# A change to a kernel

A Trainium2 kernel in raw Bass. Each change is traced through the code before it is run; then its result is given, and at the end why.

## The inputs

From the reference program:

~~~python
kernel_name = 'mk_gps_d1_gnn_r8_44b1e4'
~~~

The reference program's inputs, by name, type and shape:

~~~text
x: float32 [1250, 512]
src: int32 [40000]
dst: int32 [40000]
edge_attr_20: float32 [40000, 20]
edge_attr_3: float32 [40000, 3]
edge_weight: float32 [40000]
L0_gnn_W_in2f_s: float32 [128, 128]
L0_gnn_W_in2f_v: float32 [128, 128]
L0_gnn_Wf1: float32 [20, 128]
L0_gnn_bf1: float32 [128]
L0_gnn_Wf2: float32 [128, 768]
L0_gnn_bf2: float32 [768]
L0_gnn_W1_s: float32 [256, 128]
L0_gnn_W1_v: float32 [256, 128]
L0_gnn_W2_s: float32 [128, 128]
L0_gnn_W2_v: float32 [128, 128]
L0_mix_Wq: float32 [512, 512]
L0_mix_Wk: float32 [512, 512]
L0_mix_Wv: float32 [512, 512]
L0_mix_Wo: float32 [512, 512]
L0_mix_bo: float32 [512]
L0_ffn_Ins_tk: float32 [1, 16, 512]
L0_ffn_gate_w: float32 [512, 8]
L0_ffn_expert_w: float32 [8, 512, 512]
L0_ffn_expert_b: float32 [8, 512]
L0_ffn_gamma_w: float32 [8, 512]
L0_ffn_beta_w: float32 [8, 512, 512]
L0_ffn_rmod_w: float32 [512, 8]
~~~

## The kernel

This version passes the check below. Parts that the changes do not touch are left out, as marked.

~~~python
from contextlib import ExitStack
import numpy as np
import concourse.bass as bass
from concourse import mybir
F32 = mybir.dt.float32
F32R = mybir.dt.float32r
BF16 = mybir.dt.bfloat16
I32 = mybir.dt.int32
ALU = mybir.AluOpType
ACT = mybir.ActivationFunctionType
AX_X = mybir.AxisListType.X
ds = bass.ds
P = 128
GROUP = 512
TPG = 2
PPG = GROUP // (TPG * P)
UNROLL = 8
STEP = 4
RING = 4
LAG = 7
EPS = 1e-5
def upto(i, per, j):
    return i * per + (j + 1)
def real(count):
    return not isinstance(count, int) or count >= 1
def gps_layer(nc, x, src, dst, edge_attr_20, edge_attr_3, edge_weight, W_in2f_s, W_in2f_v, Wf1, bf1, Wf2, bf2,
              W1_s, W1_v, W2_s, W2_v, Wq, Wk, Wv, Wo, bo, Ins_tk, gate_w, expert_w, expert_b, gamma_w, beta_w,
              rmod_w, out):
    N, D = x.shape
    E, R = edge_attr_20.shape
    C = W_in2f_s.shape[0]
    KD = D // P
    NB = 10
    NT = N // NB
    HEADS, DH = 8, 64
    X8, OUT = expert_w.shape[0], expert_w.shape[2]
    NI = Ins_tk.shape[1]
    GROUPS = (E + NB * (GROUP - 1)) // GROUP
    GROUPS = -(-GROUPS // (UNROLL // PPG)) * (UNROLL // PPG)
    PAIRS = GROUPS * PPG
    NCOL = PAIRS * TPG
    FULL = E // P
    REM = E - FULL * P
    RC1 = FULL + 1
    SPARE = NCOL - FULL
    REC = 4 * C + 8
    COLS = RING * STEP
    FITER = -(-RC1 // COLS)
    LOOPED = FITER * COLS
    MITER = PAIRS // UNROLL
    GPB = UNROLL // PPG
    STEPS = RING * FITER
    MSG = 8 * C
    Y0 = float(1.0 / np.sqrt(4.0 * np.pi))
    assert NB * NT == N and NT <= P and C == P and RC1 <= LOOPED <= NCOL and REM % 32 == 0 and OUT == D
    rec_dram = nc.dram_tensor("edge_records", [NCOL * P, REC], F32, kind="Internal").ap()
    tab_dram = nc.dram_tensor("node_table", [N, 4 * C], F32, kind="Internal").ap()
    ctx = ExitStack()
    with ctx:
        def sb(name, shape, dt=F32):
            return ctx.enter_context(nc.sbuf_tensor(name, shape, dt))
        def sem(name):
            return ctx.enter_context(nc.semaphore(name))
        def sems(name, n):
            return [sem(f"{name}{k}") for k in range(n)]
        PS = ctx.enter_context(nc.psum_tensor("PS", [P, 8, 512], F32))
        X = sb("X", [P, NB, D])
        ident = sb("ident", [P, P])
        iota_f = sb("iota_f", [P, P])
        ones = sb("ones", [P, 320])
# ... lines 71 to 103 left out
        WE_SLOTS = 3
        r2_words = 16384
        r2_base = nc.sbuf_base
        R2 = sb("R2", [P, r2_words])
        at = [0]
        def r2(words):
            a = at[0]
            at[0] += words
            assert at[0] <= r2_words
            return R2[:, a:a + words]
        Fe = r2(LOOPED * R).rearrange("p (c r) -> p c r", r=R)
# ... lines 115 to 120 left out
        assert REC <= 2 * RC1
        bkt = r2(RC1)
        rnk = r2(RC1)
        tA, tB = r2(RC1), r2(RC1)
        kd = r2(SPARE)
        pd = r2(SPARE)
        fT = r2(2 * 512).rearrange("p (h n) -> p h n", h=2)
        tz = r2(2 * 512).rearrange("p (h n) -> p h n", h=2)
        hT = r2(2 * 512).rearrange("p (h n) -> p h n", h=2)
        Fst = r2(2 * STEP * R).rearrange("p (h c r) -> p h c r", h=2, r=R)
        b2_rows = r2(4 * C)
        rb_words = UNROLL * TPG * REC
        RB = R2[:, r2_words - rb_words:r2_words].rearrange("p (s t r) -> p s t r", s=UNROLL, t=TPG)
        we = R2[:, 0:WE_SLOTS * KD * OUT].rearrange("p (e k n) -> p e k n", e=WE_SLOTS, k=KD)
        sums_words = 2 * 2 * 512
        SG = R2[:, r2_words - rb_words - sums_words:r2_words - rb_words].rearrange("p (s n) -> p s n", s=2)
        EARLY = (r2_words - rb_words - sums_words) // (KD * OUT)
        r1_words = 27400
        r1_base = nc.sbuf_base
        R1 = sb("R1", [P, r1_words])
        def rounded(name, word, shape, base=r1_base):
            return nc.alloc_sbuf_tensor_at(name, shape, F32R, offset=base + 4 * word)
        class Carve:
            def __init__(self, start=0):
                self.at = start
            def __call__(self, words):
                a = self.at
                self.at += words
                assert self.at <= r1_words, self.at
                return R1[:, a:a + words]
        c1 = Carve()
        wqkv = c1(3 * KD * D).rearrange("p (w k n) -> p w k n", w=3, k=KD)
        KN = c1(NB * D).rearrange("p (t n) -> p t n", t=NB)
        VN = c1(NB * D).rearrange("p (t n) -> p t n", t=NB)
        QT = c1(KD * NB * NT).rearrange("p (t k n) -> p t k n", t=NB, k=KD)
        wo = c1(KD * D).rearrange("p (k n) -> p k n", k=KD)
        c1_late = c1.at
        XN = c1(2 * D).rearrange("p (s n) -> p s n", s=2)
        XT = c1(2 * KD * NT).rearrange("p (s k n) -> p s k n", s=2, k=KD)
        TAB = c1(2 * D).rearrange("p (s n) -> p s n", s=2)
        QW = c1(D)
        wsv = c1(2 * C).rearrange("p (w n) -> p w n", w=2)
        MO = wqkv[:, 0, :, :]
# ... lines 164 to 178 left out
        ST = c2(COLS * REC).rearrange("p (s r) -> p s r", r=REC)
# ... lines 180 to 185 left out
        GB = c3(UNROLL * TPG * 4 * C).rearrange("p (s t n) -> p s t n", s=UNROLL, t=TPG)
        MB = c3(2 * TPG * 9 * C).rearrange("p (s t k n) -> p s t k n", s=2, t=TPG, k=9)
        OH = c3(UNROLL * TPG * P).rearrange("p (s t n) -> p s t n", s=UNROLL, t=TPG)
        DT = c3(2 * TPG * 3 * C).rearrange("p (s t k n) -> p s t k n", s=2, t=TPG, k=3)
        assert c3.at <= acc_at
        c4 = Carve()
        AT = c4(2 * 8 * P).rearrange("p (s k n) -> p s k n", s=2, k=8)
        S1 = c4(2 * 4 * P).rearrange("p (s k n) -> p s k n", s=2, k=4)
        sz = c4(2 * P).rearrange("p (s n) -> p s n", s=2)
        XF = c4(2 * D).rearrange("p (s n) -> p s n", s=2)
# ... lines 196 to 208 left out
        c4(4 * KD * OUT)
        assert c4.at <= acc_at
        xT_at = WE_SLOTS * KD * OUT
        assert xT_at + 2 * KD * N <= r2_words
        xT_high = rounded("xT_high", xT_at, [P, KD, N], r2_base)
        xT_low = rounded("xT_low", xT_at + KD * N, [P, KD, N], r2_base)
        wf1 = sb("wf1", [R + 1, P])
        wf2 = sb("wf2", [P, 4, C])
        b2s = sb("b2s", [3, 4, C], BF16)
        ones3 = sb("ones3", [3, P], BF16)
        rraw = KN[:, 0:2, :].rearrange("p t n -> p (t n)")[:, 0:RC1 * 3].rearrange("p (c i) -> p c i", i=3)
        ssq = KN[:, 2, 0:RC1]
        inv = KN[:, 3, 0:RC1]
# ... lines 222 to 224 left out
        b2raw = KN[0:3, 8, :]
        b2rem = KN[0:3, 9, :]
        b2p = [VN[0:3, 7 + k, 0:256].bitcast(BF16) for k in range(3)]
        consts = sem("constants_ready")
        pool_step = sem("pool_step")
        dve_step = sem("dve_step")
        act_step = sem("act_step")
        x_in = sems("x_in", 2)
        wsv_in, wqkv_in, wo_in = sem("wsv_in"), sems("wqkv_in", 3), sem("wo_in")
        bo_added = sem("bo_added")
        bo_in, ffn_small_in, w12_in = sem("bo_in"), sem("ffn_small_in"), sem("w12_in")
        edge_in, f_in, rcut_in, wf_in, b2_in = sem("edge_in"), sem("f_in"), sem("rcut_in"), sem("wf_in"), sem("b2_in")
        edge_zero = sem("edge_buffers_filled")
# ... lines 238 to 248 left out
        counts_read, places_ready = sem("counts_read"), sem("places_ready")
# ... lines 250 to 254 left out
        gamT_ready = sem("gammaT_ready")
        gam_psum = sem("gamma_psum")
        beta_in, beta_used = sems("beta_in", 4), sem("beta_used")
        router_ready = sem("router_ready")
        staged, f_staged = sem("edge_columns_staged"), sem("f_staged")
        f_used = sem("f_transposed")
        fT_ready, z_psum, h_ready = sem("fT_ready"), sem("z_psum"), sem("h_ready")
        log_stage = sem("log_stage")
        hh_ready, hl_ready = sem("h_high_ready"), sem("h_low_ready")
        wf2_h, wf2_l = sem("wf2_high_ready"), sem("wf2_low_ready")
        w_psum, w_act, w_dve = sem("filter_psum"), sem("filter_by_act"), sem("filter_by_dve")
        b2_psum, b2_ready = sem("b2_psum"), sem("b2_rows_ready")
        scattered = sems("step_scattered", RING)
# ... lines 268 to 297 left out
        XF_SPREAD = NB - 3
        def xf_bank(t):
            return 7 if t < XF_SPREAD else (0, 1, 7)[t - XF_SPREAD]
        y_banks = (3, 4, 5, 6, 0, 1, 2)
        def exists(i, c):
            return not isinstance(i, int) or RING * i + c < STEPS
        def columns_of(i, c):
            first = (i * RING + c) * STEP
            return slice(first, first + STEP) if isinstance(i, int) else ds(first, STEP)
        @block.sync
        def _(sp):
# ... lines 309 to 330 left out
            sp.wait_ge(xT_psum, NB)
            sp.dma_start(bo_b[0:NT, :], bo.rearrange("(o n) -> o n", o=1).to_broadcast([NT, D])).then_inc(bo_in, 16)
            sp.dma_start(ins_sb, Ins_tk[0]).then_inc(ffn_small_in, 16)
            sp.dma_start(gam_row, gamma_w).then_inc(ffn_small_in, 16)
# ... lines 335 to 340 left out
            for c in range(RING):
                sp.wait_ge(scattered[c], 16 * STEP * FITER)
            sp.wait_ge(empty_scattered, 16 * (NCOL - LOOPED))
            sp.wait_ge(router_ready, 1)
# ... lines 345 to 384 left out
        def _(pool):
            steps = [0]
            def step(ins):
                steps[0] += 1
                ins.then_inc(pool_step, 1)
                pool.wait_ge(pool_step, steps[0])
# ... lines 391 to 408 left out
            g.iota(iota_f[:, :], pattern=[[1, P]], base=0, channel_multiplier=0,
                   allow_small_or_imprecise_dtypes=True).then_inc(consts, 1)
            g.memset(meta[:, :, :], 0.0)
            g.memset(rcut[:, :], 0.0)
            g.memset(Fe[:, FULL:LOOPED, :], 0.0).then_inc(edge_zero, 1)
            g.memset(ones3[:, :], 1.0)
            g.affine_select(out=tie, in_=ones[:, 0:X8 * X8].rearrange("p (a b) -> p a b", b=X8), compare_op=ALU.is_gt,
                            fill=0.0, base=0, pattern=[[1, X8], [-1, X8]], channel_multiplier=0)
            g.iota(kd[:, :], pattern=[[P, SPARE]], base=-REM, channel_multiplier=1,
                   allow_small_or_imprecise_dtypes=True)
            g.iota(goff[:, :], pattern=[[1, GROUPS]], base=0, channel_multiplier=0).then_inc(consts, 1)
            pool.wait_ge(edge_zero, 2)
            g.dma_start(rcut[:, 0:FULL], edge_weight[0:P * FULL].rearrange("(p c) -> p c", p=P)).then_inc(rcut_in, 16)
            g.dma_start(rcut[0:REM, FULL:RC1], edge_weight.rearrange("(n o) -> n o", o=1)[P * FULL:E, :])\
                .then_inc(rcut_in, 16)
            g.dma_start(wf2raw, Wf2[:, 0:4 * C]).then_inc(wf_in, 16)
            g.dma_start(b2raw, bf2.rearrange("(o n) -> o n", o=1)[:, 0:4 * C].to_broadcast([3, 4 * C]))\
                .then_inc(b2_in, 16)
            g.dma_start(wf1[0:R, :], Wf1).then_inc(wf_in, 16)
            g.dma_start(wf1[R:R + 1, :], bf1.rearrange("(o n) -> o n", o=1)).then_inc(wf_in, 16)
            pool.wait_ge(b2_parts, 1)
            for k in range(3):
                g.dma_start(b2s[k:k + 1, :, :].rearrange("p k n -> p (k n)"), b2p[k][k:k + 1, :])\
                    .then_inc(b2_placed, 16)
            pool.wait_ge(v_psum, 1)
            g.dma_start(Fe[:, 0:FULL, :], edge_attr_20[0:P * FULL, :].rearrange("(p c) r -> p c r", p=P))\
                .then_inc(f_in, 16)
            g.dma_start(Fe[0:REM, FULL, :], edge_attr_20[P * FULL:E, :]).then_inc(f_in, 16)
            pool.wait_ge(xn_ready, NB)
            pool.wait_ge(bo_in, 16)
            g.tensor_tensor(X[0:NT, :, :], X[0:NT, :, :], bo_b[0:NT, :].unsqueeze(1).to_broadcast([NT, NB, D]),
                            ALU.add).then_inc(bo_added, 1)
            pool.wait_ge(places_ready, 1)
            g.memset(empty, 0.0).then_inc(empty_ready, 1)
            pool.wait_ge(empty_ready, 1)
# ... lines 444 to 453 left out
            def scatter(i):
                for j in range(COLS):
                    if j % STEP == 0:
                        pool.wait_ge(w_act, upto(i, RING, j // STEP))
                    else:
                        pool.wait_ge(w_dve, upto(i, RING * (STEP - 1), j // STEP * (STEP - 1) + j % STEP - 1))
                    pool.wait_ge(staged, upto(i, RING, j // STEP))
                    pool.sem_inc(indirect_turn, 1)
                    place = bass.IndirectOffsetOnAxis(ap=idxst[:, j:j + 1], axis=0)
                    g.indirect_dma_start(out=rec_dram, out_offset=place,
                                         in_=ST[:, j, :], in_offset=None).then_inc(scattered[j // STEP], 16)
            scatter(0)
            with pool.Fori(1, FITER) as i:
                scatter(i)
            def flush(i, q, static):
                n = i * GPB + q
                word = pool.value_load(goff[0:1, n:n + 1] if static else goff[0:1, ds(n, 1)], min_val=0,
                                       max_val=(NB - 1) * MSG)
                pool.wait_ge(sums_out, upto(i, GPB, q))
                if not static or n:
                    pool.wait_ge(flushed, n)
                dst_ap = acc[0:NT, ds(word, MSG)]
                g.tensor_tensor(dst_ap, dst_ap, SG[0:NT, q % 2, :], ALU.add).then_inc(flushed, 1)
# ... lines 477 to 513 left out
        def _(act):
# ... lines 515 to 520 left out
            def evac_xT(t):
                act.wait_ge(xT_psum, t + 1)
                if t >= 2:
                    act.wait_ge(v_psum, t - 1)
                a.activation(XT[:, t % 2, :, :].rearrange("p k n -> p (k n)"), PS[:, t % 2, 0:KD * NT], ACT.Copy)\
                    .then_inc(xT_ready, 1)
            evac_xT(0)
            for t in range(NB):
# ... lines 529 to 539 left out
                act.wait_ge(v_psum, t + 1)
                a.activation(VN[0:NT, t, :], PS[0:NT, 5, :], ACT.Copy).then_inc(v_ready, 1)
                act.wait_ge(qT_psum, t + 1)
                a.activation(QT[:, t, :, :].rearrange("p k n -> p (k n)"), PS[:, 6, 0:KD * NT], ACT.Copy)\
# ... lines 544 to 548 left out
                a.activation(ctxT[r, :, hh * DH:(hh + 1) * DH],
                             PS[r, 0, :].rearrange("p (k n) -> p k n", k=KD)[:, :, hh * DH:(hh + 1) * DH], ACT.Copy)\
                    .then_inc(ctx_ready, 1)
            for k in range(KD):
                act.wait_ge(mo_psum, k + 1)
                a.activation(MO[:, k, :], PS[:, 1 + k % 2, :], ACT.Copy).then_inc(mo_ready, 1)
            a.activation(fT[0:32, :, :].rearrange("p h n -> p (h n)"),
                         ones[0:32, 0:1].to_broadcast([32, 2 * 512]), ACT.Copy).then_inc(act_step, 1)
            act.wait_ge(act_step, 1)
            a.activation(wf2_high[:, :, :], wf2[:, :, :], ACT.Copy).then_inc(wf2_h, 1)
            act.wait_ge(b2_psum, 1)
            a.activation(b2_rows, PS[:, 3, :], ACT.Copy).then_inc(b2_ready, 1)
            def radial(i, c):
                m = i * RING + c
                act.wait_ge(f_used, m + 1)
                if real(m - 1):
                    act.wait_ge(z_psum, m - 1)
                a.activation(fT[0:R, c % 2, :], PS[0:R, 0, :], ACT.Copy).then_inc(fT_ready, 1)
            def log_part(i, c):
                m = i * RING + c
                h = c % 2
                act.wait_ge(z_psum, m + 1)
                if real(m - 1):
                    act.wait_ge(h_ready, m - 1)
                a.activation(tz[:, h, :], PS[:, 1 + h, :], ACT.Abs).then_inc(log_stage, 1)
                act.wait_ge(log_stage, m * 3 + 1)
                a.activation(tz[:, h, :], tz[:, h, :], ACT.Exp, scale=-1.0).then_inc(log_stage, 1)
                act.wait_ge(log_stage, m * 3 + 2)
                a.activation(tz[:, h, :], tz[:, h, :], ACT.Ln, bias=half[:, 0:1], scale=0.5).then_inc(log_stage, 1)
            def high(i, c):
                m = i * RING + c
                act.wait_ge(h_ready, m + 1)
                if real((m - 1) * STEP):
                    act.wait_ge(w_psum, (m - 1) * STEP)
                a.activation(h_high[:, c % 2, :], hT[:, c % 2, :], ACT.Copy).then_inc(hh_ready, 1)
            def first_column(i, c):
                m = i * RING + c
                act.wait_ge(w_psum, m * STEP + 1)
                act.wait_ge(staged, m + 1)
                a.activation(ST[:, c * STEP, 0:4 * C], PS[:, 3, :], ACT.Copy).then_inc(w_act, 1)
            def filters(i):
                for c in range(RING):
                    if exists(i, c + 1):
                        high(i, c + 1)
                    first_column(i, c)
                    if exists(i, c + 3):
                        log_part(i, c + 3)
                    if exists(i, c + 4):
                        radial(i, c + 4)
# ... lines 598 to 612 left out
            def x_terms(i, s, first):
                for t in range(TPG):
                    act.wait_ge(gathered[s], i * (16 * TPG) + 16 * TPG)
                    if s >= 2:
                        act.wait_ge(b_ready, upto(i, per, (s - 2) * TPG + t))
                    elif not first:
                        act.wait_ge(b_ready, upto(i - 1, per, (s + UNROLL - 2) * TPG + t))
                    a.activation(DT[:, s % 2, t, 0, :], GB[:, s, t, C:2 * C], ACT.Copy,
                                 scale=RB[:, s, t, 4 * C:4 * C + 1]).then_inc(dot1, 1)
            def c_messages(i, s):
                for t in range(TPG):
                    act.wait_ge(ac_ready, upto(i, per, s * TPG + t))
                    for k in range(3):
                        last = a.activation(MB[:, s % 2, t, 2 + k, :], MB[:, s % 2, t, 8, :], ACT.Copy,
                                            scale=RB[:, s, t, 4 * C + k:4 * C + k + 1])
                    last.then_inc(c_ready, 1)
            def sums_from_psum(i, q, first):
                act.wait_ge(summed, upto(i, per, (q + 1) * PPG * TPG - 1))
                if q >= 2 or not first:
                    act.wait_ge(flushed, i * GPB + q - 1)
                a.activation(SG[0:NT, q % 2, :], PS[0:NT, 2 * q:2 * q + 2, :].rearrange("p b n -> p (b n)"),
                             ACT.Copy).then_inc(sums_out, 1)
            def scalar_messages(i, first, last):
                for s in range(UNROLL):
                    if s + 1 < UNROLL:
                        x_terms(i, s + 1, first)
                    elif not last:
                        x_terms(i + 1, 0, False)
                    if s % PPG:
                        if s > 1:
                            sums_from_psum(i, s // PPG - 1, first)
                        elif not first:
                            sums_from_psum(i - 1, GPB - 1, False)
                    c_messages(i, s)
# ... lines 647 to 652 left out
            def evac_sums(t):
                act.wait_ge(aT_psum, t + 1)
                if t >= 2:
                    act.wait_ge(sv_psum, t - 1)
                for b in range(2):
                    last = a.activation(AT[:, t % 2, 4 * b:4 * b + 4, 0:NT],
                                        PS[:, 4 * (t % 2) + b, 0:4 * NT].rearrange("p (k n) -> p k n", n=NT), ACT.Copy)
                last.then_inc(aT_ready, 1)
            def ssp_part(t):
                h = t % 2
                act.wait_ge(sv_psum, t + 1)
                if t >= 2:
                    act.wait_ge(g_psum, t - 1)
                a.activation(sz[:, h, 0:NT], PS[:, 4 * h + 2, 0:NT], ACT.Abs).then_inc(s_abs, 1)
                a.activation(S1[:, h, 1:4, 0:NT], PS[:, 4 * h + 2, NT:4 * NT].rearrange("p (k n) -> p k n", n=NT),
                             ACT.Copy).then_inc(v1_ready, 1)
                act.wait_ge(s_abs, 2 * t + 1)
                a.activation(sz[:, h, 0:NT], sz[:, h, 0:NT], ACT.Exp, scale=-1.0).then_inc(s_abs, 1)
                act.wait_ge(s_abs, 2 * t + 2)
                a.activation(sz[:, h, 0:NT], sz[:, h, 0:NT], ACT.Ln, bias=half[:, 0:1], scale=0.5).then_inc(s_ln, 1)
            def split_high(e):
                if e < EARLY:
                    act.wait_ge(we_early_in, 16 * EARLY * KD)
                else:
                    act.wait_ge(we_in[(e - EARLY) % WE_SLOTS], 16 * ((e - EARLY) // WE_SLOTS + 1))
                if e >= 2:
                    act.wait_ge(eo_psum, (e - 1) * NB)
                a.activation(we_high[:, e % 2, :, :], we[:, e % WE_SLOTS, :, :], ACT.Copy).then_inc(we_split_h, 1)
            def inverse_std(t):
                act.wait_ge(var2_ready, t + 1)
                a.activation(rstd[0:NT, t:t + 1], var_eps[0:NT, t:t + 1], ACT.Ln).then_inc(std2_step, 1)
                act.wait_ge(std2_step, t + 1)
                a.activation(rstd[0:NT, t:t + 1], rstd[0:NT, t:t + 1], ACT.Exp, scale=-0.5).then_inc(std2_ready, 1)
            def xT_high_part(t):
                act.wait_ge(xfT_psum, t + 1)
                a.activation(xT_high[:, :, t * NT:(t + 1) * NT],
                             PS[:, xf_bank(t), 0:KD * NT].rearrange("p (k n) -> p k n", k=KD),
                             ACT.Copy).then_inc(xT_h, 1)
            act.wait_ge(summed, NCOL)
            a.activation(gate_high[:, :, :], gate[:, :, :], ACT.Copy).then_inc(gate_h, 1)
            evac_sums(0)
            for t in range(NB + 4):
# ... lines 695 to 704 left out
            for q, (t0, n) in enumerate(quads):
                act.wait_ge(logitT_psum, q + 1)
                a.activation(comb_t[0:X8, t0:t0 + n, :], PS[0:X8, 3 + q, 0:n * NT].rearrange("p (t n) -> p t n", t=n),
                             ACT.Copy).then_inc(logitT_ready, 1)
            act.wait_ge(shift_ready, 1)
            a.activation(prob[0:NT], prob[0:NT], ACT.Exp).then_inc(prob_exp, 1)
            split_high(1)
            for q, (t0, n) in enumerate(quads):
                act.wait_ge(combT_psum, q + 1)
                a.activation(comb_t[0:X8, t0:t0 + n, :],
                             PS[0:X8, (0, 1, 3)[q], 0:n * NT].rearrange("p (t n) -> p t n", t=n),
                             ACT.Copy).then_inc(combT_ready, 1)
            for e in range(2, X8):
                split_high(e)
        @block.vector
        def _(dve):
            v = nc.vector
            steps = [0]
            def step(ins):
                steps[0] += 1
                ins.then_inc(dve_step, 1)
                dve.wait_ge(dve_step, steps[0])
# ... lines 727 to 740 left out
            def normal(t):
                if t >= 2:
                    dve.wait_ge(xT_psum, t - 1)
                v.tensor_scalar(XN[0:NT, t % 2, :], X[0:NT, t, :], mean[0:NT, t:t + 1], rstd[0:NT, t:t + 1],
                                ALU.subtract, ALU.mult).then_inc(xn_ready, 1)
            normal(0)
            normal(1)
# ... lines 748 to 752 left out
            step(v.tensor_copy(meta[:, 0:RC1, 4].bitcast(I32), dsti))
            dve.wait_ge(nrm_root, 1)
            step(v.reciprocal(inv, inv))
            step(v.tensor_tensor(meta[:, 0:RC1, 0:3], rraw, inv.unsqueeze(2).to_broadcast([P, RC1, 3]), ALU.mult))
            def filter_weights():
                dve.wait_ge(b2_in, 16)
                dve.wait_ge(wf_in, 48)
                w4 = wf2raw.rearrange("p (g f a) -> p g a f", g=2, a=2)
                r4 = b2raw.rearrange("p (g f a) -> p g a f", g=2, a=2)
                step(v.tensor_copy(wf2[:, :, :].rearrange("p (g a) f -> p g a f", g=2), w4))
                step(v.tensor_copy(b2rem.rearrange("p (g a f) -> p g a f", g=2, a=2), r4))
                step(v.tensor_scalar(wf2[:, 2, :], wf2[:, 2, :], float(np.sqrt(3.0)), None, ALU.mult))
                step(v.tensor_scalar(b2rem[:, 2 * C:3 * C], b2rem[:, 2 * C:3 * C], float(np.sqrt(3.0)), None, ALU.mult))
                for k in range(3):
                    last = v.tensor_copy(b2p[k], b2rem)
                    if k < 2:
                        step(last)
                        step(v.tensor_tensor(b2rem, b2rem, b2p[k], ALU.subtract))
                last.then_inc(b2_parts, 1)
            def receiving_blocks():
                step(v.tensor_copy(srcf, srci))
                step(v.memset(srcf[REM:P, FULL:RC1], 1e6))
                step(v.tensor_scalar(bkt, srcf, float(NT), None, ALU.is_ge))
                for b in range(2, NB + 1):
                    step(v.scalar_tensor_tensor(bkt, srcf, float(b * NT), bkt, ALU.is_ge, ALU.add))
                v.scalar_tensor_tensor(meta[:, 0:RC1, 3], bkt, -float(NT), srcf, ALU.mult, ALU.add)
                step(v.memset(rnk, 0.0))
            def count_block(t):
                step(v.tensor_scalar(tA, bkt, float(t), None, ALU.is_equal))
                step(v.tensor_tensor_scan(tB, ones[:, 0:RC1], tA, 0.0, ALU.mult, ALU.add))
                v.tensor_copy(cnt[:, t:t + 1], tB[:, RC1 - 1:RC1]).then_inc(counts_ready, 1)
                step(v.tensor_tensor(tA, tA, tB, ALU.mult))
                step(v.tensor_tensor(rnk, rnk, tA, ALU.add))
            def shift(bank, dst, mx, psum_ready, t, signal):
                dve.wait_ge(psum_ready, t + 1)
                src3 = PS[0:NT, bank, :].rearrange("p (h d) -> p h d", h=HEADS)
                step(v.reduce_max(mx[0:NT, :], src3, AX_X))
                v.tensor_tensor(dst.rearrange("p (h d) -> p h d", h=HEADS), src3,
                                mx[0:NT, :].unsqueeze(2).to_broadcast([NT, HEADS, DH]), ALU.subtract)\
                    .then_inc(signal, 1)
            def normalise(dst, sm, exp_ready, t, signal):
                dve.wait_ge(exp_ready, t + 1)
                d3 = dst.rearrange("p (h d) -> p h d", h=HEADS)
                step(v.reduce_sum(sm[0:NT, :], d3, AX_X))
                step(v.reciprocal(sm[0:NT, :], sm[0:NT, :]))
                v.tensor_tensor(d3, d3, sm[0:NT, :].unsqueeze(2).to_broadcast([NT, HEADS, DH]), ALU.mult)\
                    .then_inc(signal, 1)
# ... lines 800 to 841 left out
            step(v.tensor_copy(posi[:, RC1:NCOL], pd[:, 1:SPARE]))
            v.tensor_copy(posi[REM:P, FULL:RC1], pd[REM:P, 0:1]).then_inc(places_ready, 1)
            dve.wait_ge(mi_psum, 1)
            step(v.tensor_scalar(mi, PS[:, 7, 0:KD], 1.0 / NI, None, ALU.mult))
            step(v.memset(z_mi, 0.0))
            for e in range(X8):
                v.tensor_copy(z_mi[:, :, e, e], mi)
            v.tensor_copy(mi_bc, mi.unsqueeze(2).to_broadcast([P, KD, P])).then_inc(z_ready, 1)
            v.tensor_copy(gamT, PS[:, 7, X8:(KD + 1) * X8].rearrange("p (k e) -> p k e", k=KD)).then_inc(gamT_ready, 1)
            def stage_f(i, c):
                m = i * RING + c
                if real(m - 1):
                    dve.wait_ge(f_used, m - 1)
                v.tensor_copy(Fst[:, c % 2, :, :], Fe[:, columns_of(i, c), :]).then_inc(f_staged, 1)
            def stage(i, c):
                cols = columns_of(i, c)
                if real(i):
                    dve.wait_ge(scattered[c], i * (16 * STEP))
                v.tensor_copy(ST[:, c * STEP:(c + 1) * STEP, 4 * C:REC], meta[:, cols, :])
                v.tensor_copy(idxst[:, c * STEP:(c + 1) * STEP], posi[:, cols]).then_inc(staged, 1)
            def hidden(i, c):
                m = i * RING + c
                h = c % 2
                dve.wait_ge(log_stage, m * 3 + 3)
                if real(m - 1):
                    dve.wait_ge(hh_ready, m - 1)
                    dve.wait_ge(hl_ready, m - 1)
                v.scalar_tensor_tensor(hT[:, h, :], PS[:, 1 + h, :], 0.0, tz[:, h, :], ALU.max, ALU.add)\
                    .then_inc(h_ready, 1)
            def low(i, c):
                m = i * RING + c
                h = c % 2
                dve.wait_ge(hh_ready, m + 1)
                if real((m - 1) * STEP):
                    dve.wait_ge(w_psum, (m - 1) * STEP)
                v.tensor_tensor(h_low[:, h, :], hT[:, h, :], h_high[:, h, :].bitcast(F32), ALU.subtract)\
                    .then_inc(hl_ready, 1)
            def column(i, c, j):
                m = i * RING + c
                dve.wait_ge(w_psum, m * STEP + j + 1)
                v.tensor_tensor(ST[:, c * STEP + j, 0:4 * C], PS[:, 3 + j, :], b2_rows, ALU.add)\
                    .then_inc(w_dve, 1)
            def filters(i):
                for c in range(RING):
                    stage(i, c)
                    if exists(i, c + 2):
                        hidden(i, c + 2)
                    if exists(i, c + 1):
                        low(i, c + 1)
                    column(i, c, 1)
                    column(i, c, 2)
                    if exists(i, c + 5):
                        stage_f(i, c + 5)
                    column(i, c, 3)
            dve.wait_ge(f_in, 32)
            stage_f(0, 0)
            stage_f(0, 1)
            dve.wait_ge(bo_added, 1)
            for t in range(NB):
                dve.wait_ge(y_psum, t + 1)
                v.tensor_tensor(X[0:NT, t, :], X[0:NT, t, :], PS[0:NT, y_banks[t % len(y_banks)], :], ALU.add)\
                    .then_inc(mix_added, 1)
            dve.wait_ge(gam_psum, 1)
            v.tensor_copy(gam8, PS[:, 6, 0:X8])
            v.tensor_copy(rgam, PS[:, 6, 8:8 + X8])
            step(v.tensor_copy(gcol[0:X8, :], PS[0:X8, 6, 16:17]))
            stage_f(0, 2)
            stage_f(0, 3)
            step(v.tensor_copy(tA[:, 0:GROUPS], goff[:, :]))
            step(v.tensor_scalar(tB[:, 0:GROUPS], tA[:, 0:GROUPS], endg[:, 0:1], None, ALU.is_ge))
            for b in range(1, NB - 1):
                step(v.scalar_tensor_tensor(tB[:, 0:GROUPS], tA[:, 0:GROUPS], endg[:, b:b + 1], tB[:, 0:GROUPS],
                                            ALU.is_ge, ALU.add))
            step(v.tensor_scalar(goff[:, :], tB[:, 0:GROUPS], float(MSG), None, ALU.mult))
            dve.wait_ge(w12_in, 16 * 5)
            v.tensor_scalar(w1s[:, :, :], w1s[:, :, :], float(1 / np.sqrt(2 * C)), None, ALU.mult)
            v.tensor_scalar(w1v[:, :, :], w1v[:, :, :], float(1 / np.sqrt(2 * C)), None, ALU.mult)
            v.tensor_scalar(w2s[:, :], w2s[:, :], float(1 / np.sqrt(C)), None, ALU.mult)
            v.tensor_scalar(w2v[:, :], w2v[:, :], float(1 / np.sqrt(C)), None, ALU.mult)
            dve.wait_ge(rcut_in, 32)
            step(v.tensor_copy(meta[:, :, 5], rcut))
            dve.wait_ge(wf2_h, 1)
            v.tensor_tensor(wf2_low[:, :, :], wf2[:, :, :], wf2_high[:, :, :].bitcast(F32), ALU.subtract)\
                .then_inc(wf2_l, 1)
            hidden(0, 0)
            hidden(0, 1)
            stage_f(0, 4)
            dve.wait_ge(beta_used, X8)
            v.scalar_tensor_tensor(bb[0:X8, :], be_row, gcol[0:X8, :], PS[0:X8, 7, :], ALU.mult, ALU.add)\
                .then_inc(router_ready, 1)
            dve.wait_ge(router_ready, 1)
            dve.wait_ge(b2_ready, 1)
            low(0, 0)
            filters(0)
# ... lines 936 to 939 left out
            def messages(i, first):
                per = UNROLL * TPG
                for s in range(UNROLL):
# ... lines 943 to 962 left out
                    v.tensor_tensor(MB[:, s % 2, :, 5:8, :],
                                    GB[:, s, :, C:4 * C].rearrange("p t (k n) -> p t k n", k=3),
                                    w4[:, :, 3:4, :].to_broadcast([P, TPG, 3, C]), ALU.mult).then_inc(d_ready, TPG)
                    for t in range(TPG):
                        if not first:
# ... lines 968 to 973 left out
            for c in range(RING):
                dve.wait_ge(scattered[c], 16 * STEP * FITER)
            messages(0, True)
            with dve.Fori(1, MITER) as i:
                messages(i, False)
            def activate(t):
                dve.wait_ge(s_ln, t + 1)
                dve.wait_ge(v1_ready, t + 1)
                v.scalar_tensor_tensor(S1[:, t % 2, 0, 0:NT], PS[:, 4 * (t % 2) + 2, 0:NT], 0.0, sz[:, t % 2, 0:NT],
                                       ALU.max, ALU.add).then_inc(s_ready, 1)
            def add_gnn(t):
                gnn = PS[0:NT, 3, :]
                dve.wait_ge(g_psum, t + 1)
                v.tensor_tensor(X[0:NT, t, 0:C], X[0:NT, t, 0:C], gnn[:, 0:C], ALU.add)
                xi = X[0:NT, t, C:D].rearrange("p (c i) -> p c i", i=3)
                v.tensor_tensor(xi, xi, gnn[:, C:D].rearrange("p (i c) -> p c i", i=3), ALU.add).then_inc(x1_ready, 1)
                dve.wait_ge(x1_ready, t + 1)
                step(v.bn_stats(stats[0:NT, t, :], X[0:NT, t, :]))
                step(v.bn_aggr(aggr[0:NT, t, :], stats[0:NT, t, :]))
                v.tensor_scalar(var_eps[0:NT, t:t + 1], aggr[0:NT, t, 1:2], EPS, None, ALU.add).then_inc(var2_ready, 1)
            def normal2_odd(t):
                dve.wait_ge(rstd2_ready, t + 1)
                if t >= 2:
                    dve.wait_ge(xfT_psum, t - 1)
                v.tensor_scalar(XF[0:NT, 1, :], X[0:NT, t, :], aggr[0:NT, t, 0:1], rstd[0:NT, t:t + 1], ALU.subtract,
                                ALU.mult).then_inc(xf_odd, 1)
            def xT_low_part(t):
                dve.wait_ge(xT_h, t + 1)
                v.tensor_tensor(xT_low[:, :, t * NT:(t + 1) * NT],
                                PS[:, xf_bank(t), 0:KD * NT].rearrange("p (k n) -> p k n", k=KD),
                                xT_high[:, :, t * NT:(t + 1) * NT].bitcast(F32), ALU.subtract).then_inc(xT_l, 1)
            def split_low(e):
                dve.wait_ge(we_split_h, e + 1)
                if e >= 2:
                    dve.wait_ge(eo_psum, (e - 1) * NB)
                v.tensor_tensor(we_low[:, e % 2, :, :], we[:, e % WE_SLOTS, :, :], we_high[:, e % 2, :, :].bitcast(F32),
                                ALU.subtract).then_inc(we_split_l, 1)
# ... lines 1011 to 1068 left out
        def _(pe):
# ... lines 1070 to 1072 left out
            def transpose_x(t):
                pe.wait_ge(xn_ready, t + 1)
                if t >= 2:
                    pe.wait_ge(xT_ready, t - 1)
                for k in range(KD):
                    src_ap = XN[0:NT, t % 2, 0:C] if k == 0 else XN[0:NT, t % 2, C + k - 1:D:3]
                    last = te.transpose(PS[:, t % 2, k * NT:(k + 1) * NT], src_ap, idn)
                last.then_inc(xT_psum, 1)
# ... lines 1081 to 1116 left out
            te.matmul(PS[:, 7, 0:NB], ltri[:, :], cnt, start=True, stop=True)
            te.matmul(PS[:, 7, NB:2 * NB], ones[:, 0:P], cnt, start=True, stop=True).then_inc(counts_psum, 1)
            pe.wait_ge(wo_in, 16)
            pe.wait_ge(ctx_ready, 2)
            for k in range(KD):
                if k >= 2:
                    pe.wait_ge(mo_ready, k - 1)
                elif k == 1:
                    pe.wait_ge(tab_ready, NB)
                te.matmul(PS[:, 1 + k % 2, :], ctxT[:, k, :], wo[:, k, :], start=True, stop=True).then_inc(mo_psum, 1)
            for t in range(NB):
                pe.wait_ge(mo_ready, KD)
# ... lines 1129 to 1154 left out
            def transposes(i, c):
                m = i * RING + c
                pe.wait_ge(f_staged, m + 1)
                if real(m):
                    pe.wait_ge(fT_ready, m)
                for j in range(STEP):
                    last = te.transpose(PS[0:R, 0, j * P:(j + 1) * P], Fst[:, c % 2, j, :], ident[:, :])
                last.then_inc(f_used, 1)
            def layer1(i, c):
                m = i * RING + c
                pe.wait_ge(fT_ready, m + 1)
                if real(m - 1):
                    pe.wait_ge(h_ready, m - 1)
                te.matmul(PS[:, 1 + c % 2, :], wf1[:, :], fT[0:R + 1, c % 2, :], start=True, stop=True)\
                    .then_inc(z_psum, 1)
            pe.wait_ge(b2_placed, 48)
            b2_parts3 = b2s[:, :, :].rearrange("p k n -> p (k n)")
            te.matmul(PS[:, 3, :], ones3[:, :], b2_parts3, start=True, stop=True).then_inc(b2_psum, 1)
            pe.wait_ge(act_step, 1)
            transposes(0, 0)
            transposes(0, 1)
            for e in range(X8):
                if e == 1:
                    layer1(0, 0)
                    transposes(0, 2)
                elif e == 2:
                    layer1(0, 1)
                    transposes(0, 3)
                elif e == 4:
                    layer1(0, 2)
                pe.wait_ge(beta_in[e % 4], 16 * (e // 4 + 1))
                for k in range(KD):
                    last = te.matmul(PS[0:X8, 7, :], z_mi[:, k, e, :], bslot[e % 4][:, k, :],
                                     start=(e == 0 and k == 0), stop=(e == X8 - 1 and k == KD - 1))
                last.then_inc(beta_used, 1)
            pe.wait_ge(router_ready, 1)
            pe.wait_ge(b2_ready, 1)
            pe.wait_ge(wf2_l, 1)
            def layer2(i, c, j):
                m = i * RING + c
                if j == 0:
                    pe.wait_ge(hl_ready, m + 1)
                if real(m) and j == 0:
                    pe.wait_ge(w_act, m)
                elif real(m):
                    pe.wait_ge(w_dve, (m - 1) * (STEP - 1) + j)
                edges = slice(j * P, (j + 1) * P)
                if j == 0:
                    te.matmul(PS[:, 3, :], ones3[:, :], b2_parts3, start=True, stop=False)
                for part, weights in ((h_high, wf2_high), (h_high, wf2_low), (h_low, wf2_high)):
                    last = te.matmul(PS[:, 3 + j, :], part[:, c % 2, edges],
                                     weights[:, :, :].rearrange("p k n -> p (k n)"),
                                     start=(j > 0 and weights is wf2_high and part is h_high), stop=part is h_low)
                last.then_inc(w_psum, 1)
            def filters(i):
                for c in range(RING):
                    layer2(i, c, 0)
                    if exists(i, c + 3):
                        layer1(i, c + 3)
                    layer2(i, c, 1)
                    if exists(i, c + 4):
                        transposes(i, c + 4)
                    layer2(i, c, 2)
                    layer2(i, c, 3)
# ... lines 1219 to 1222 left out
            pe.wait_ge(h_ready, STEPS)
            pe.wait_ge(fT_ready, STEPS)
            pe.wait_ge(w_act, STEPS)
            pe.wait_ge(w_dve, STEPS * (STEP - 1))
            def sums(i, first):
                per = UNROLL * TPG
# ... lines 1229 to 1247 left out
            def transpose_sums(t):
                if t >= 2:
                    pe.wait_ge(aT_ready, t - 1)
                for k in range(8):
                    last = te.transpose(PS[:, 4 * (t % 2) + k // 4, (k % 4) * NT:(k % 4 + 1) * NT],
                                        acc[0:NT, t * MSG + k * C:t * MSG + (k + 1) * C], idn)
                last.then_inc(aT_psum, 1)
            def first_mixing(t):
                h, bank = t % 2, 4 * (t % 2) + 2
                pe.wait_ge(aT_ready, t + 1)
                if t >= 2:
                    pe.wait_ge(s_ready, t - 1)
                    pe.wait_ge(v1_ready, t - 1)
                for k in range(2):
                    te.matmul(PS[:, bank, 0:NT], w1s[:, k, :], AT[:, h, k, 0:NT], start=(k == 0), stop=(k == 1))
                for k in range(2):
                    last = te.matmul(PS[:, bank, NT:4 * NT].rearrange("p (k n) -> p k n", n=NT), w1v[:, k, :],
                                     AT[:, h, 2 + 3 * k:5 + 3 * k, 0:NT], start=(k == 0), stop=(k == 1))
                last.then_inc(sv_psum, 1)
            def second_mixing(t):
                h = t % 2
                pe.wait_ge(s_ready, t + 1)
                pe.wait_ge(v1_ready, t + 1)
                if t:
                    pe.wait_ge(x1_ready, t)
                for k in range(4):
                    last = te.matmul(PS[0:NT, 3, k * C:(k + 1) * C], S1[:, h, k, 0:NT],
                                     w2v[:, :] if k else w2s[:, :], start=True, stop=True)
                last.then_inc(g_psum, 1)
            def transpose_xf(t):
                pe.wait_ge(xf_odd if t % 2 else xf_even, t // 2 + 1)
                if t:
                    pe.wait_ge(xT_l, t if t <= XF_SPREAD else XF_SPREAD)
                if t >= XF_SPREAD:
                    pe.wait_ge(aT_ready, NB)
                for k in range(KD):
                    last = te.transpose(PS[:, xf_bank(t), k * NT:(k + 1) * NT], XF[0:NT, t % 2, k * P:(k + 1) * P], idn)
                last.then_inc(xfT_psum, 1)
# ... lines 1286 to 1298 left out
            def split_product(psum, xs, ws):
                (xh, xl), (wh, wl) = xs, ws
                terms = [(m, w, k) for k in range(KD) for m, w in ((xh, wh), (xh, wl), (xl, wh))]
                for n, (m, w, k) in enumerate(terms):
                    last = te.matmul(psum, m[:, k, :], w[:, k, :], start=(n == 0), stop=(n == len(terms) - 1))
                return last
# ... lines 1305 to 1341 left out
_INS = ["x", "src", "dst", "edge_attr_20", "edge_attr_3", "edge_weight", "L0_gnn_W_in2f_s", "L0_gnn_W_in2f_v",
# ... lines 1343 to 1345 left out
def kernel(**inputs):
# ... lines 1347 to 1350 left out
    for name in _INS:
        a = np.ascontiguousarray(inputs[name])
        arrays[f"in_{name}"] = a
        args.append(nc.dram_tensor(f"in_{name}", a.shape, mybir.dt.from_np(a.dtype), kind="ExternalInput").ap())
    shape = tuple(np.shape(inputs["x"]))
    args.append(nc.dram_tensor("out_0", shape, F32, kind="ExternalOutput").ap())
# ... lines 1357 to 1359 left out
~~~

## The check

Each version is built for the chip and then run in the instruction-level simulator with its race detector on. The run must end, and the outputs must be finite and agree with the reference within bounds. A version can fail by a data race, a semaphore race, a deadlock, NaN or inf, wrong values, a read of memory that it has not written, or a refusal by the build. The simulator fills memory that was never written with NaN and refuses most reads of bytes that still belong to an earlier tile.

## Change 1, to the kernel above

~~~diff
--- before.py
+++ after.py
@@ -124,10 +124,13 @@
         tA, tB = r2(RC1), r2(RC1)
         kd = r2(SPARE)
         pd = r2(SPARE)
-        fT = r2(2 * 512).rearrange("p (h n) -> p h n", h=2)
+        at[0] = -(-at[0] // 8) * 8
+        fT_at = at[0]
+        r2(2 * 512)
         tz = r2(2 * 512).rearrange("p (h n) -> p h n", h=2)
         hT = r2(2 * 512).rearrange("p (h n) -> p h n", h=2)
-        Fst = r2(2 * STEP * R).rearrange("p (h c r) -> p h c r", h=2, r=R)
+        Fst_at = at[0]
+        Fst = r2(2 * STEP * P).rearrange("p (h c r) -> p h c r", h=2, r=P)
         b2_rows = r2(4 * C)
         rb_words = UNROLL * TPG * REC
         RB = R2[:, r2_words - rb_words:r2_words].rearrange("p (s t r) -> p s t r", s=UNROLL, t=TPG)
@@ -140,6 +143,8 @@
         R1 = sb("R1", [P, r1_words])
         def rounded(name, word, shape, base=r1_base):
             return nc.alloc_sbuf_tensor_at(name, shape, F32R, offset=base + 4 * word)
+        fT = rounded("fT", fT_at, [P, 2, 512], r2_base)
+        Fst_high = rounded("Fst_high", Fst_at, [P, 2, STEP, P], r2_base)
         class Carve:
             def __init__(self, start=0):
                 self.at = start
@@ -212,7 +217,9 @@
         assert xT_at + 2 * KD * N <= r2_words
         xT_high = rounded("xT_high", xT_at, [P, KD, N], r2_base)
         xT_low = rounded("xT_low", xT_at + KD * N, [P, KD, N], r2_base)
-        wf1 = sb("wf1", [R + 1, P])
+        wf1 = sb("wf1", [P, P])
+        wf1_high = sb("wf1_high", [P, P], F32R)
+        wf1_low = sb("wf1_low", [P, P], F32R)
         wf2 = sb("wf2", [P, 4, C])
         b2s = sb("b2s", [3, 4, C], BF16)
         ones3 = sb("ones3", [3, P], BF16)
@@ -228,7 +235,6 @@
         consts = sem("constants_ready")
         pool_step = sem("pool_step")
         dve_step = sem("dve_step")
-        act_step = sem("act_step")
         x_in = sems("x_in", 2)
         wsv_in, wqkv_in, wo_in = sem("wsv_in"), sems("wqkv_in", 3), sem("wo_in")
         bo_added = sem("bo_added")
@@ -258,6 +264,7 @@
         router_ready = sem("router_ready")
         staged, f_staged = sem("edge_columns_staged"), sem("f_staged")
         f_used = sem("f_transposed")
+        f_high = sem("f_high_staged")
         fT_ready, z_psum, h_ready = sem("fT_ready"), sem("z_psum"), sem("h_ready")
         log_stage = sem("log_stage")
         hh_ready, hl_ready = sem("h_high_ready"), sem("h_low_ready")
@@ -412,6 +419,7 @@
             g.memset(rcut[:, :], 0.0)
             g.memset(Fe[:, FULL:LOOPED, :], 0.0).then_inc(edge_zero, 1)
             g.memset(ones3[:, :], 1.0)
+            step(g.memset(wf1[:, :], 0.0))
             g.affine_select(out=tie, in_=ones[:, 0:X8 * X8].rearrange("p (a b) -> p a b", b=X8), compare_op=ALU.is_gt,
                             fill=0.0, base=0, pattern=[[1, X8], [-1, X8]], channel_multiplier=0)
             g.iota(kd[:, :], pattern=[[P, SPARE]], base=-REM, channel_multiplier=1,
@@ -426,6 +434,7 @@
                 .then_inc(b2_in, 16)
             g.dma_start(wf1[0:R, :], Wf1).then_inc(wf_in, 16)
             g.dma_start(wf1[R:R + 1, :], bf1.rearrange("(o n) -> o n", o=1)).then_inc(wf_in, 16)
+            g.dma_start(wf1[32:32 + R, :], Wf1).then_inc(wf_in, 16)
             pool.wait_ge(b2_parts, 1)
             for k in range(3):
                 g.dma_start(b2s[k:k + 1, :, :].rearrange("p k n -> p (k n)"), b2p[k][k:k + 1, :])\
@@ -552,9 +561,8 @@
             for k in range(KD):
                 act.wait_ge(mo_psum, k + 1)
                 a.activation(MO[:, k, :], PS[:, 1 + k % 2, :], ACT.Copy).then_inc(mo_ready, 1)
-            a.activation(fT[0:32, :, :].rearrange("p h n -> p (h n)"),
-                         ones[0:32, 0:1].to_broadcast([32, 2 * 512]), ACT.Copy).then_inc(act_step, 1)
-            act.wait_ge(act_step, 1)
+            act.wait_ge(wf_in, 64)
+            a.activation(wf1_high[:, :], wf1[:, :], ACT.Copy).then_inc(wf2_h, 1)
             a.activation(wf2_high[:, :, :], wf2[:, :, :], ACT.Copy).then_inc(wf2_h, 1)
             act.wait_ge(b2_psum, 1)
             a.activation(b2_rows, PS[:, 3, :], ACT.Copy).then_inc(b2_ready, 1)
@@ -563,7 +571,7 @@
                 act.wait_ge(f_used, m + 1)
                 if real(m - 1):
                     act.wait_ge(z_psum, m - 1)
-                a.activation(fT[0:R, c % 2, :], PS[0:R, 0, :], ACT.Copy).then_inc(fT_ready, 1)
+                a.activation(fT[:, c % 2, :], PS[:, 0, :], ACT.Copy).then_inc(fT_ready, 1)
             def log_part(i, c):
                 m = i * RING + c
                 h = c % 2
@@ -756,7 +764,7 @@
             step(v.tensor_tensor(meta[:, 0:RC1, 0:3], rraw, inv.unsqueeze(2).to_broadcast([P, RC1, 3]), ALU.mult))
             def filter_weights():
                 dve.wait_ge(b2_in, 16)
-                dve.wait_ge(wf_in, 48)
+                dve.wait_ge(wf_in, 64)
                 w4 = wf2raw.rearrange("p (g f a) -> p g a f", g=2, a=2)
                 r4 = b2raw.rearrange("p (g f a) -> p g a f", g=2, a=2)
                 step(v.tensor_copy(wf2[:, :, :].rearrange("p (g a) f -> p g a f", g=2), w4))
@@ -852,7 +860,12 @@
                 m = i * RING + c
                 if real(m - 1):
                     dve.wait_ge(f_used, m - 1)
-                v.tensor_copy(Fst[:, c % 2, :, :], Fe[:, columns_of(i, c), :]).then_inc(f_staged, 1)
+                v.tensor_copy(Fst_high[:, c % 2, :, 0:R], Fe[:, columns_of(i, c), :]).then_inc(f_high, 1)
+            def stage_f_low(i, c):
+                m = i * RING + c
+                dve.wait_ge(f_high, m + 1)
+                v.tensor_tensor(Fst[:, c % 2, :, 32:32 + R], Fe[:, columns_of(i, c), :], Fst[:, c % 2, :, 0:R],
+                                ALU.subtract).then_inc(f_staged, 1)
             def stage(i, c):
                 cols = columns_of(i, c)
                 if real(i):
@@ -889,13 +902,20 @@
                     if exists(i, c + 1):
                         low(i, c + 1)
                     column(i, c, 1)
+                    if exists(i, c + 5):
+                        stage_f(i, c + 5)
                     column(i, c, 2)
                     if exists(i, c + 5):
-                        stage_f(i, c + 5)
+                        stage_f_low(i, c + 5)
                     column(i, c, 3)
+            dve.wait_ge(places_ready, 1)
+            step(v.memset(Fst[:, :, :, :], 0.0))
+            step(v.memset(Fst[:, :, :, R:R + 1], 1.0))
             dve.wait_ge(f_in, 32)
             stage_f(0, 0)
             stage_f(0, 1)
+            stage_f_low(0, 0)
+            stage_f_low(0, 1)
             dve.wait_ge(bo_added, 1)
             for t in range(NB):
                 dve.wait_ge(y_psum, t + 1)
@@ -907,6 +927,8 @@
             step(v.tensor_copy(gcol[0:X8, :], PS[0:X8, 6, 16:17]))
             stage_f(0, 2)
             stage_f(0, 3)
+            stage_f_low(0, 2)
+            stage_f_low(0, 3)
             step(v.tensor_copy(tA[:, 0:GROUPS], goff[:, :]))
             step(v.tensor_scalar(tB[:, 0:GROUPS], tA[:, 0:GROUPS], endg[:, 0:1], None, ALU.is_ge))
             for b in range(1, NB - 1):
@@ -920,12 +942,14 @@
             v.tensor_scalar(w2v[:, :], w2v[:, :], float(1 / np.sqrt(C)), None, ALU.mult)
             dve.wait_ge(rcut_in, 32)
             step(v.tensor_copy(meta[:, :, 5], rcut))
-            dve.wait_ge(wf2_h, 1)
+            dve.wait_ge(wf2_h, 2)
+            v.tensor_tensor(wf1_low[:, :], wf1[:, :], wf1_high[:, :].bitcast(F32), ALU.subtract).then_inc(wf2_l, 1)
             v.tensor_tensor(wf2_low[:, :, :], wf2[:, :, :], wf2_high[:, :, :].bitcast(F32), ALU.subtract)\
                 .then_inc(wf2_l, 1)
             hidden(0, 0)
             hidden(0, 1)
             stage_f(0, 4)
+            stage_f_low(0, 4)
             dve.wait_ge(beta_used, X8)
             v.scalar_tensor_tensor(bb[0:X8, :], be_row, gcol[0:X8, :], PS[0:X8, 7, :], ALU.mult, ALU.add)\
                 .then_inc(router_ready, 1)
@@ -1158,19 +1182,20 @@
                 if real(m):
                     pe.wait_ge(fT_ready, m)
                 for j in range(STEP):
-                    last = te.transpose(PS[0:R, 0, j * P:(j + 1) * P], Fst[:, c % 2, j, :], ident[:, :])
+                    last = te.transpose(PS[:, 0, j * P:(j + 1) * P], Fst[:, c % 2, j, :], ident[:, :])
                 last.then_inc(f_used, 1)
             def layer1(i, c):
                 m = i * RING + c
                 pe.wait_ge(fT_ready, m + 1)
                 if real(m - 1):
                     pe.wait_ge(h_ready, m - 1)
-                te.matmul(PS[:, 1 + c % 2, :], wf1[:, :], fT[0:R + 1, c % 2, :], start=True, stop=True)\
+                te.matmul(PS[:, 1 + c % 2, :], wf1_high[:, :], fT[:, c % 2, :], start=True, stop=False)
+                te.matmul(PS[:, 1 + c % 2, :], wf1_low[:, :], fT[:, c % 2, :], start=False, stop=True)\
                     .then_inc(z_psum, 1)
             pe.wait_ge(b2_placed, 48)
             b2_parts3 = b2s[:, :, :].rearrange("p k n -> p (k n)")
             te.matmul(PS[:, 3, :], ones3[:, :], b2_parts3, start=True, stop=True).then_inc(b2_psum, 1)
-            pe.wait_ge(act_step, 1)
+            pe.wait_ge(wf2_l, 1)
             transposes(0, 0)
             transposes(0, 1)
             for e in range(X8):
@@ -1189,7 +1214,7 @@
                 last.then_inc(beta_used, 1)
             pe.wait_ge(router_ready, 1)
             pe.wait_ge(b2_ready, 1)
-            pe.wait_ge(wf2_l, 1)
+            pe.wait_ge(wf2_l, 2)
             def layer2(i, c, j):
                 m = i * RING + c
                 if j == 0:
~~~

### Trace

1. The diff in order.
   - `fT` becomes an F32R tensor [P, 2, 512] at `fT_at` inside R2, after `at[0]` is rounded up to a multiple of 8.
   - `Fst` grows from 2·4·R to 2·4·128 words, and `Fst_high` names the same bytes as F32R.
   - `wf1` becomes [P, P]; `wf1_high` and `wf1_low` are new F32R tensors.
   - `act_step` is removed and `f_high` is added.
   - Pool gains a stepped memset of `wf1` and a third `wf1` DMA into partitions 32 to 32+R−1; `wf_in` totals move from 48 to 64.
   - ACT drops the ones fill of `fT`, waits `wf_in` 64, writes `wf1_high` and increments `wf2_h`; `radial` copies all 128 partitions of bank 0.
   - DVE splits staging into `stage_f` (`f_high`) and `stage_f_low` (`f_staged`), adds two memsets of `Fst`, and adds the `wf1_low` subtraction with an increment of `wf2_l`.
   - PE transposes 128 columns into bank 0 and runs `layer1` as two accumulating matmuls. `pe.wait_ge(act_step, 1)` becomes `pe.wait_ge(wf2_l, 1)`, and the later wait becomes 2.

2. Space. R2 gains 1024 − 160 = 864 words (with R = 20) plus at most 7 for alignment, all inside the fixed 16384 words and guarded by `assert at[0] <= r2_words`. The full sum needs E and the unprinted carve lines, so it cannot be formed. Outside R2, `wf1` keeps 512 bytes per partition and the two new tensors add 1024 bytes. Nothing printed makes this overflow.

3. Are the bytes of `wf1` all written before `wf1_high` reads 128 partitions? Pool runs `step(g.memset(wf1[:, :], 0.0))`, which waits on `pool_step` before going on. Three DMAs follow: rows 0 to 19, row 20 and rows 32 to 51, which are disjoint. With the `wf2raw` DMA the increments on `wf_in` are 4 × 16 = 64. ACT and DVE both wait for the full 64, so no partial count is used. This closes.

4. Contents of `Fst`. `step(v.memset(Fst[:, :, :, :], 0.0))` and then `step(v.memset(Fst[:, :, :, R:R + 1], 1.0))` fill every column before staging, each waited. `stage_f` writes columns 0 to 19 as F32R, and `stage_f_low` waits `f_high` ≥ m+1 and writes columns 32 to 51. After the transpose, row 20 of `fT` is 1 and meets the bias row of `wf1`. Rows 32 to 51 hold the residual and meet the second copy of Wf1. Rows 21 to 31 and 52 to 127 are zero on both sides. The algebra is right: (F_high + F_low)·Wf1 + bf1, with the weight split into high and low.

5. Operands. Both `layer1` matmuls take F32R stationary and moving operands of K = 128 and N = 512, and their output is one 2 KiB bank. The first has `start=True` and the second `start=False` to the same bank, so the second accumulates, as the Trainium skill's PSUM page describes. The transposes write 4 × 128 fp32 columns of bank 0, exactly one bank. ACT and DVE write the F32R tiles in SBUF. No illegal operand appears.

6. Counts of the split staging. For m = 0 and 1, `stage_f` has no wait on `f_used`, because `real(m - 1)` is false for −1 and 0. For m = 2 it waits `f_used` ≥ 1, and for m = 3 it waits `f_used` ≥ 2. Inside `filters(0)`, c = 0 stages m = 5 and waits `f_used` ≥ 4. The low part follows one `column` later with `f_high` ≥ 6. Each m increments `f_high` and `f_staged` once, so the totals stay aligned.

7. The moved PE wait. What must have happened before `pe.wait_ge(wf2_l, 1)` passes? The first increment is DVE's `v.tensor_tensor(wf1_low[:, :], ...).then_inc(wf2_l, 1)`. Reading the DVE stream in order from the staging:
   - `stage_f(0, 0)`, `stage_f(0, 1)` and their low parts;
   - the wait for `bo_added` and ten additions on `y_psum`;
   - the wait for `gam_psum` and three copies;
   - `stage_f(0, 2)`, which executes `dve.wait_ge(f_used, 1)`;
   - `stage_f(0, 3)`, which executes `dve.wait_ge(f_used, 2)`;
   - the low parts, the `goff` work, the w1 and w2 scalings, the wait for `rcut_in`, then `dve.wait_ge(wf2_h, 2)` and finally `wf1_low`.

8. Who raises `f_used` to 1? Only `transposes` does, through `last.then_inc(f_used, 1)`. On PE the first call is `transposes(0, 0)`, and it comes directly after `pe.wait_ge(wf2_l, 1)`. PE lines left out before this point precede `def transposes`, so they cannot call it. The `f_used` semaphore is therefore 0 while PE stands at that wait.

9. Can any stream break the cycle? PE waits for `wf2_l` ≥ 1 at value 0. DVE is held at `f_used` ≥ 1 in `stage_f(0, 2)` and issues `wf1_low` only later in its stream. ACT can finish `wf1_high`, `wf2_high` and `b2_rows` (`wf2_h` = 2, `b2_ready` = 1), but `radial` for m = 0 then waits `f_used` ≥ 1. Pool and SP increment neither semaphore. The removed wait was on `act_step`, which ACT raised without needing DVE's later work. The new wait depends on an instruction behind DVE's own wait on PE. The cycle holds on every schedule.

10. Remaining places, briefly. `wf2_l` ≥ 2 before `layer2` counts two increments from one engine. `b2_psum` is issued before the new PE wait, so ACT's `b2_rows` is not part of the cycle. The `Fst` memsets come after `places_ready`, so the count scratch in the same region is finished on DVE itself.

11. Weighing. Steps 2 to 6 give no certain fault before this point. The loop between PE at `wf2_l` ≥ 1 and DVE at `f_used` ≥ 1 is met before the first transpose of edge features and does not depend on timing. The forecast is that the run stops there with the engines waiting on each other.

Verdict before the run: it deadlocks (chance of passing: 2 in 100).

### Result

The version read memory that it had not written, or went out of bounds.

~~~text
RuntimeError: Attempt to read data for sbuf tensor R2 (id: 21) accessed memory that's potentially conflicting with
  - Fst_high_50 (line 145, 
~~~

## Trying a fix

The message, cut after `Fst_high_50 (line 145, `, says that a read through `R2` meets bytes owned by `Fst_high`. `stage_f` writes columns 0 to R through `Fst_high`; `stage_f_low` then reads them as `Fst`, a view of `R2`. The line `Fst_high = rounded("Fst_high", Fst_at, ...)`, laid over the bytes of `Fst`, set this off. The transposes, too, read columns written through both names. A repair can use one owner for every access. Making `Fst` an F32 bitcast of `Fst_high` covers memsets, subtraction and transposes, and keeps the rounding.

The cycle of steps 7 to 9 stands behind it: `wf1_low` follows `f_used` waits that PE cannot meet. Subtracting right after the `y_psum` additions cures it, since those need only `mo_ready`, which ACT raises just before `wf1_high`.

~~~diff
--- before.py
+++ after.py
@@ -131,5 +131,5 @@
         hT = r2(2 * 512).rearrange("p (h n) -> p h n", h=2)
         Fst_at = at[0]
-        Fst = r2(2 * STEP * P).rearrange("p (h c r) -> p h c r", h=2, r=P)
+        r2(2 * STEP * P)
         b2_rows = r2(4 * C)
         rb_words = UNROLL * TPG * REC
@@ -146,4 +146,5 @@
         fT = rounded("fT", fT_at, [P, 2, 512], r2_base)
         Fst_high = rounded("Fst_high", Fst_at, [P, 2, STEP, P], r2_base)
+        Fst = Fst_high[:, :, :, :].bitcast(F32)
         class Carve:
             def __init__(self, start=0):
@@ -922,4 +923,6 @@
                 v.tensor_tensor(X[0:NT, t, :], X[0:NT, t, :], PS[0:NT, y_banks[t % len(y_banks)], :], ALU.add)\
                     .then_inc(mix_added, 1)
+            dve.wait_ge(wf2_h, 1)
+            v.tensor_tensor(wf1_low[:, :], wf1[:, :], wf1_high[:, :].bitcast(F32), ALU.subtract).then_inc(wf2_l, 1)
             dve.wait_ge(gam_psum, 1)
             v.tensor_copy(gam8, PS[:, 6, 0:X8])
@@ -944,5 +947,4 @@
             step(v.tensor_copy(meta[:, :, 5], rcut))
             dve.wait_ge(wf2_h, 2)
-            v.tensor_tensor(wf1_low[:, :], wf1[:, :], wf1_high[:, :].bitcast(F32), ALU.subtract).then_inc(wf2_l, 1)
             v.tensor_tensor(wf2_low[:, :, :], wf2[:, :, :], wf2_high[:, :, :].bitcast(F32), ALU.subtract)\
                 .then_inc(wf2_l, 1)
~~~

Every access through `Fst` or `Fst_high` now carries the owner `Fst_high`, and the first `wf2_l` increment no longer stands behind `f_used`. The order of the two increments, hence the later count of 2, is unchanged, and no space is added. The remaining risks are an F32 memset through the bitcast view, left-out PE lines around `y_psum`, and a race or value fault that the stop concealed. A pass is likelier than not. Chance of passing: 80 in 100.

The patched version passed the check.

The pass bears out both mends together; neither was run alone, nor on a chip. One name for `Fst` only quiets the check, while the moved subtraction cures the cycle. PE's first transposes still wait for `wf1_low`, which `layer1` alone reads; by the printed lines a wait before `layer1(0, 0)` would serve.

"need only `mo_ready`" is too strong: `dve.wait_ge(bo_added, 1)` also precedes them, and PE lines there are left out, so the claim that the additions need nothing behind PE's wait on `wf2_l` rests partly on the pass. "columns 0 to R" is one too many: `stage_f` writes columns 0 to R − 1, and column R comes from the memset. Between `mo_ready` and `wf1_high` stands `act.wait_ge(wf_in, 64)`.

## Why change 1 failed

The rule comes from the check: the simulator refuses most reads of bytes last written under another tensor's name. Before the change `Fst` was written and read under R2 alone. A chip would not be harmed: both names give the same addresses, and `dve.wait_ge(f_high, m + 1)` orders the read.

The cycle would stop a chip too: a wait needs an increment not itself behind that wait. `act_step` met this, since ACT raised it without DVE's later work.

The trace in hindsight. What step 4 states holds, but it missed the fault. It noted that `stage_f` writes "columns 0 to 19 as F32R" and that `stage_f_low` follows, but never asked under which name the subtraction reads them. Step 5 went wrong: it declared "No illegal operand appears", having looked at dtype and shape alone. The printed contrast was `low`, which reads `h_high[:, h, :].bitcast(F32)`, the name that was written.

Steps 7 to 9 hold as code reading. That hang was not reached, since `stage_f_low(0, 0)` stands earlier on DVE than `stage_f(0, 2)`, so step 11's forecast of where the run stops is false.

To carry over. When a change lays a second named tensor over bytes of another, check for each read that the bytes were last written under the name being read, even where semaphores order the two; a bitcast view keeps its tensor's name. After finding a deadlock, check what the engines execute before they reach it.
